# A change to a kernel

A Trainium2 kernel in raw Bass. Each change is traced through the code before it is run; then its result is given, and at the end why.

## The reference

~~~python
import numpy as np
import jax
import jax.numpy as jnp
def _softmax(x, axis=-1):
    return jax.nn.softmax(x, axis=axis)
def _gelu(x):
    return jax.nn.gelu(x, approximate=True)
def _silu(x):
    return jax.nn.silu(x)
def _sigmoid(x):
    return jax.nn.sigmoid(x)
def _layernorm(x, axis=-1, eps=1e-05):
    m = jnp.mean(x, axis=axis, keepdims=True)
    v = jnp.var(x, axis=axis, keepdims=True)
    return (x - m) / jnp.sqrt(v + eps)
def _scatter_add(tgt, idx, src, axis=0):
    return tgt.at[idx].add(src)
def _segment_sum(src, seg, n):
    return jax.ops.segment_sum(src, seg, n)
kernel_name = 'mk_seq_postln_d1_jaxref_r8_ede411'
def setup_inputs(seed: int=0):
    np.random.seed(seed)
    _w = jnp.asarray
    def _L0_attn_setup():
        import jax, jax.numpy as jnp
        import numpy as np
        IN_FEATURES = 256
        HEAD_NUM = 64
        D = IN_FEATURES // HEAD_NUM
        SCALE = float(np.sqrt(D))
        key = jax.random.key(seed)
        ks = jax.random.split(key, 9)
        F = IN_FEATURES
        x = jax.random.normal(ks[0], (4, 128, F), dtype=jnp.float32)
        w = lambda k: jax.random.normal(k, (F, F), dtype=jnp.float32) * 0.02
        b = lambda k: jax.random.normal(k, (F,), dtype=jnp.float32) * 0.01
        return {'x': x, 'Wq': w(ks[1]), 'bq': b(ks[2]), 'Wk': w(ks[3]), 'bk': b(ks[4]), 'Wv': w(ks[5]), 'bv': b(ks[6]), 'Wo': w(ks[7]), 'bo': b(ks[8])}
    _L0_attn_in = _L0_attn_setup()
    def _L0_ffn_setup():
        import jax, jax.numpy as jnp
        import numpy as np
        GROUP_SIZE = 64
        def ternary_quant(w_fp32, g=GROUP_SIZE):
            w = w_fp32.astype(jnp.bfloat16)
            w_g = w.reshape(-1, g)
            scale = jnp.clip(jnp.mean(jnp.abs(w_g), axis=-1, keepdims=True), 1e-08, None)
            q = jnp.clip(jnp.round(w_g / scale), -1, 1)
            w_hat = (q * scale).reshape(w.shape)
            return w + jax.lax.stop_gradient(w_hat - w)
        def rms_norm(x):
            eps = jnp.finfo(x.dtype).eps.astype(jnp.float32)
            xf = x.astype(jnp.float32)
            inv = jax.lax.rsqrt(jnp.mean(xf * xf, axis=-1, keepdims=True) + eps)
            return (xf * inv).astype(x.dtype)
        key = jax.random.key(seed)
        k1, k2, k3 = jax.random.split(key, 3)
        B, S, D = (2, 256, 256)
        H = 4 * D
        x = jax.random.normal(k1, (B, S, D), dtype=jnp.float32).astype(jnp.bfloat16)
        w_gate_up = jax.random.normal(k2, (2 * H, D), dtype=jnp.float32) * 0.02
        w_proj = jax.random.normal(k3, (D, H), dtype=jnp.float32) * 0.02
        return {'x': x, 'w_gate_up': w_gate_up, 'w_proj': w_proj}
    _L0_ffn_in = _L0_ffn_setup()
    _d = {'L0_attn_x': _L0_attn_in['x'], 'L0_attn_Wq': _L0_attn_in['Wq'], 'L0_attn_bq': _L0_attn_in['bq'], 'L0_attn_Wk': _L0_attn_in['Wk'], 'L0_attn_bk': _L0_attn_in['bk'], 'L0_attn_Wv': _L0_attn_in['Wv'], 'L0_attn_bv': _L0_attn_in['bv'], 'L0_attn_Wo': _L0_attn_in['Wo'], 'L0_attn_bo': _L0_attn_in['bo'], 'L0_ffn_w_gate_up': _L0_ffn_in['w_gate_up'], 'L0_ffn_w_proj': _L0_ffn_in['w_proj']}
    _x0 = _d['L0_attn_x']
    _d['L0_attn_x'] = jax.random.normal(jax.random.fold_in(jax.random.key(seed), 1), (4, 256, 256), dtype=_x0.dtype)
    del _x0
    return _d
def reference(L0_attn_x, L0_attn_Wq, L0_attn_bq, L0_attn_Wk, L0_attn_bk, L0_attn_Wv, L0_attn_bv, L0_attn_Wo, L0_attn_bo, L0_ffn_w_gate_up, L0_ffn_w_proj):
    def _L0_attn_ref(x, Wq, bq, Wk, bk, Wv, bv, Wo, bo):
        import jax, jax.numpy as jnp
        import numpy as np
        IN_FEATURES = 256
        HEAD_NUM = 64
        D = IN_FEATURES // HEAD_NUM
        SCALE = float(np.sqrt(D))
        B, S, F = x.shape
        d = D
        h = F // d
        q = x @ Wq + bq
        k = x @ Wk + bk
        v = x @ Wv + bv
        def to_heads(t):
            return t.reshape(B, S, d, h).transpose(0, 2, 1, 3)
        q, k, v = (to_heads(q), to_heads(k), to_heads(v))
        scores = jnp.einsum('bdsh,bdth->bdst', q, k) / SCALE
        weights = jax.nn.softmax(scores, axis=-1)
        feats = jnp.einsum('bdst,bdth->bdsh', weights, v)
        feats = feats.transpose(0, 2, 1, 3).reshape(B, S, F)
        return feats @ Wo + bo
    def _L0_ffn_ref(x, w_gate_up, w_proj):
        import jax, jax.numpy as jnp
        import numpy as np
        GROUP_SIZE = 64
        def ternary_quant(w_fp32, g=GROUP_SIZE):
            w = w_fp32.astype(jnp.bfloat16)
            w_g = w.reshape(-1, g)
            scale = jnp.clip(jnp.mean(jnp.abs(w_g), axis=-1, keepdims=True), 1e-08, None)
            q = jnp.clip(jnp.round(w_g / scale), -1, 1)
            w_hat = (q * scale).reshape(w.shape)
            return w + jax.lax.stop_gradient(w_hat - w)
        def rms_norm(x):
            eps = jnp.finfo(x.dtype).eps.astype(jnp.float32)
            xf = x.astype(jnp.float32)
            inv = jax.lax.rsqrt(jnp.mean(xf * xf, axis=-1, keepdims=True) + eps)
            return (xf * inv).astype(x.dtype)
        wq_gu = ternary_quant(w_gate_up)
        gu = jnp.einsum('bsd,hd->bsh', x, wq_gu)
        gate, up = jnp.split(gu, 2, axis=-1)
        h = jax.nn.silu(gate) * up
        hn = rms_norm(h)
        wq_p = ternary_quant(w_proj)
        return jnp.einsum('bsh,dh->bsd', hn, wq_p)
    x = L0_attn_x
    x = _layernorm(x + _L0_attn_ref(x, L0_attn_Wq, L0_attn_bq, L0_attn_Wk, L0_attn_bk, L0_attn_Wv, L0_attn_bv, L0_attn_Wo, L0_attn_bo), axis=-1)
    x = _layernorm(x + _L0_ffn_ref(x, L0_ffn_w_gate_up, L0_ffn_w_proj), axis=-1)
    return x
_drawn_inputs = setup_inputs
def setup_inputs(seed=0):
    import zlib
    import numpy as np
    out = dict(_drawn_inputs(seed))
    spreads = {}
    factors = {'L0_attn_Wq': 8.0,
     'L0_attn_bq': 8.0,
     'L0_attn_Wk': 8.0,
     'L0_attn_bk': 64.0,
     'L0_attn_Wv': 7.458,
     'L0_attn_bv': 8.0,
     'L0_attn_Wo': 6.632,
     'L0_attn_bo': 26.852}
    for name, (base, spread) in spreads.items():
        noise = np.random.default_rng([zlib.crc32(name.encode()), seed]).standard_normal(out[name].shape)
        drawn = base * np.exp(spread * noise) if base else spread * noise
        out[name] = jnp.asarray(drawn.astype(out[name].dtype))
    for name, factor in factors.items():
        out[name] = (out[name] * factor).astype(out[name].dtype)
    return out
~~~

## The kernel

This version passes the check below. Parts that the changes do not touch are left out, as marked.

~~~python
from contextlib import ExitStack
import numpy as np
import concourse.bass as bass
from concourse import mybir
ALU = mybir.AluOpType
ACT = mybir.ActivationFunctionType
AX_X = mybir.AxisListType.X
F32 = mybir.dt.float32
F32R = mybir.dt.float32r
BF16 = mybir.dt.bfloat16
U16 = mybir.dt.uint16
P = 128
BANK = 512
LN_EPS = 1e-5
RMS_EPS = float(np.finfo(np.float32).eps)
SCALE_FLOOR = 1e-8
GROUP = 64
SIGN_BIT, MAGNITUDE_BITS, BF16_TWO = 0x8000, 0x7FFF, 0x4000
def post_norm_layer(nc: bass.Bass, x, xT, wq, bq, wk, bk, wv, bv, wo, bo, w_gu, w_proj, out):
    B, S, F = x.shape
    ROWS = B * S
    TILES = ROWS // P
    FK = F // P
    ST = S // P
    HEADS = 4
    HD = F // HEADS
    STEPS = B * HEADS
    GU_CHUNKS = w_gu.shape[1]
    PR_CHUNKS = w_proj.shape[1] * F // BANK
    CHUNKS = GU_CHUNKS + PR_CHUNKS
    H = GU_CHUNKS * BANK // FK // 2
    HK = H // P
    HJ = H // BANK
    SCORE_SCALE = 1.0 / float(np.sqrt(HEADS))
    with ExitStack() as ctx:
        def sb(name, shape, dt):
            return ctx.enter_context(nc.sbuf_tensor(name, shape, dt))
        def sem(name):
            return ctx.enter_context(nc.semaphore(name))
        x_T = sb("x_T", [P, FK, ROWS], F32)
        x_rows = sb("x_rows", [P, TILES, F], F32)
# ... lines 42 to 44 left out
        bv_s = sb("bv_s", [P, 2, F], F32)
        bo_s = sb("bo_s", [P, 2, F], F32)
# ... lines 47 to 53 stand in the diff
        x1_rows = sb("x1_rows", [P, TILES, F], F32)
        x1T_hi = sb("x1T_hi", [P, FK, ROWS], F32R)
        x1T_lo = sb("x1T_lo", [P, FK, ROWS], F32R)
        neg_max = sb("neg_max", [P, STEPS, ST], F32)
        row_sum = sb("row_sum", [P, STEPS, ST], F32)
        inv_sum = sb("inv_sum", [P, STEPS, ST], F32)
        w_raw = sb("w_raw", [P, GU_CHUNKS, BANK], F32)
# ... lines 61 to 68 stand in the diff
        half_pow = sb("half_pow", [P, 2], F32)
        ln1_stats = sb("ln1_stats", [P, TILES, 6], F32)
        ln1_mv = sb("ln1_mv", [P, TILES, 2], F32)
        ln1_ve = sb("ln1_ve", [P, TILES], F32)
        ln1_rstd = sb("ln1_rstd", [P, TILES], F32)
        h = q_T[:, :, :].rearrange("p a (j n) -> p a j n", j=HJ)
# ... lines 75 to 86 left out
        bank = [ctx.enter_context(nc.psum_tensor(f"bank{i}", [P, BANK], F32)) for i in range(8)]
        proj_bank = bank[0:2]
        score_bank = bank[2:4]
        trans_bank = bank[4:6]
# ... lines 91 to 93 left out
        in_xT = [sem("in_xT0"), sem("in_xT1")]
        in_wq, in_wk, in_wv, in_wo = sem("in_wq"), sem("in_wk"), sem("in_wv"), sem("in_wo")
        in_bias = sem("in_bias")
        in_bv, in_bo, in_x = sem("in_bv"), sem("in_bo"), sem("in_x")
        in_w = [sem(f"in_w{i}") for i in range(3)]
        consts = sem("consts")
        mean_ready = sem("mean_ready")
        bq_ready = sem("bq_ready")
        xbo_ready = sem("xbo_ready")
        proj_ready = sem("proj_ready")
        qk_ready = sem("qk_ready")
        v_ready = sem("v_ready")
        scores_ready = sem("scores_ready")
        max_ready = sem("max_ready")
        exp_done = sem("exp_done")
# ... lines 109 to 116 stand in the diff
        x1_pre_ready = sem("x1_pre_ready")
        ln1_seq = sem("ln1_seq")
        ln1_pow = sem("ln1_pow")
        x1_ready = sem("x1_ready")
        x1T_ready = sem("x1T_ready")
        x1T_hi_ready = sem("x1T_hi_ready")
# ... lines 123 to 128 stand in the diff
        ste_seq = sem("ste_seq")
        w_final = sem("w_final")
# ... lines 131 to 137 left out
        hT_lo_ready = sem("hT_lo_ready")
        y_ready = sem("y_ready")
        rms_seq = sem("rms_seq")
        rms_pow = sem("rms_pow")
        z_ready = sem("z_ready")
        ln2_seq = sem("ln2_seq")
# ... lines 144 to 166 stand in the diff
            return freed[use_of(kind, half, ct)][1]
        block = ctx.enter_context(nc.Block())
        @block.sync
        def _(sp):
            halfs = [slice(0, ROWS // 2), slice(ROWS // 2, ROWS)]
            sp.dma_start(x_T[:, :, halfs[0]], xT[:, :, halfs[0]]).then_inc(in_xT[0], 16)
# ... lines 173 to 191 left out
        def _(act):
# ... lines 193 to 196 left out
            def take_qk(p):
                kind, half, ct = uses[p]
                act.wait_ge(proj_ready, p + 1)
                cols = slice(half * BANK, half * BANK + BANK)
                if kind == "q":
                    act.activation(q_T[:, ct, cols], proj_bank[p % 2][:, :], ACT.Identity,
                                   bias=bq_half[:, ct:ct + 1], scale=SCORE_SCALE).then_inc(qk_ready, 1)
                else:
                    act.activation(k_T[:, ct, cols], proj_bank[p % 2][:, :], ACT.Identity,
# ... lines 206 to 215 stand in the diff
                act.wait_ge(pt_ready, n + 1)
# ... lines 217 to 223 stand in the diff
                    act.wait_ge(attn_ready, b - 1)
                act.copy(feats_T[:, b % 2, :, :].rearrange("p k s -> p (k s)"),
                         feat_bank[:, :]).then_inc(feats_ready, 1)
            def split_x1T(b):
# ... lines 228 to 257 stand in the diff
                    act.wait_ge(hT_ready, 2 * (i - 2) + j + 1)
                    act.wait_ge(sq_ready, i - 1)
                act.activation(h[:, i % 2, j, :], proj_bank[j][:, :], ACT.Silu).then_inc(silu_done, 1)
            def squares(i):
                act.wait_ge(h_ready, 2 * i + 2)
                if i >= 1:
                    act.wait_ge(sq_ready, i)
                act.activation(h_square[:, :], h[:, i % 2, :, :].rearrange("p j n -> p (j n)"),
                               ACT.Square, accum_out=sq_sum[:, i:i + 1]).then_inc(sq_ready, 1)
            def split_hT(i, j):
                act.wait_ge(hT_ready, 2 * i + j + 1)
# ... lines 269 to 284 stand in the diff
            dve.wait_ge(mean_ready, 1)
            for g in range(P // GROUP):
                part = slice(g * GROUP, (g + 1) * GROUP)
                dve.memset(group_mean[part, part], 1.0 / GROUP).then_inc(mean_ready, 1)
            dve.wait_ge(in_bias, 32)
            dve.tensor_scalar(bq_half[:, :], bq_s[:, :], SCORE_SCALE, None, ALU.mult).then_inc(bq_ready, 1)
            def take_v(p):
                _, half, i = uses[p]
                t = half * (TILES // 2) + 2 * i
                dve.wait_ge(proj_ready, p + 1)
                dve.wait_ge(in_bv, 32)
                dve.tensor_tensor(v_rows[:, t:t + 2, :].rearrange("p t n -> p (t n)"), proj_bank[p % 2][:, :],
                                  bv_s[:, :, :].rearrange("p t n -> p (t n)"), ALU.add).then_inc(v_ready, 1)
            def row_max(n):
                dve.wait_ge(scores_ready, n + 1)
                dve.tensor_reduce(neg_max[:, n, :], score_bank[n % 2][:, :].rearrange("p (t s) -> p t s", t=ST),
                                  AX_X, ALU.max, negate=True).then_inc(max_ready, 1)
            def normalise(n):
                dve.wait_ge(exp_done, 2 * n + 2)
# ... lines 304 to 339 stand in the diff
                dve.wait_ge(xbo_ready, b + 1)
                if b >= 1:
                    dve.wait_ge(x1_ready, ST * b)
                dve.tensor_tensor(x1_pre[:, :, :].rearrange("p t n -> p (t n)"), attn_bank[:, :],
                                  x_rows[:, b * ST:(b + 1) * ST, :].rearrange("p t n -> p (t n)"),
                                  ALU.add).then_inc(x1_pre_ready, 1)
                dve.wait_ge(x1_pre_ready, b + 1)
                for st, t in enumerate(ts):
                    dve.bn_stats(ln1_stats[:, t, :], x1_pre[:, st, :]).then_inc(ln1_seq, 1)
# ... lines 349 to 354 left out
            def norm1_apply(b):
                dve.wait_ge(ln1_pow, b + 1)
                for st in range(ST):
                    t = b * ST + st
                    dve.tensor_scalar(x1_rows[:, t, :], x1_pre[:, st, :], ln1_mv[:, t, 0:1],
                                      ln1_rstd[:, t:t + 1], ALU.subtract, ALU.mult).then_inc(x1_ready, 1)
            def split_x1T(b):
                dve.wait_ge(x1T_hi_ready, b + 1)
                dve.tensor_tensor(x1T_lo[:, :, b * S:(b + 1) * S],
# ... lines 364 to 394 stand in the diff
                dve.tensor_tensor(h[:, i % 2, j, :], score_bank[j][:, :], h[:, i % 2, j, :],
                                  ALU.mult).then_inc(h_ready, 1)
            def split_hT(i, j):
                dve.wait_ge(hT_hi_ready, 2 * i + j + 1)
                if i >= 2:
                    dve.wait_ge(y_ready, i - 1)
                dve.tensor_tensor(hT_lo[:, i % 2, j, :], trans_bank[j][:, :],
                                  hT_hi[:, i % 2, j, :].bitcast(F32), ALU.subtract).then_inc(hT_lo_ready, 1)
            def mean_square(i):
                dve.wait_ge(sq_ready, i + 1)
                dve.tensor_scalar(rms_ve[:, i:i + 1], sq_sum[:, i:i + 1], 1.0 / H, RMS_EPS,
                                  ALU.mult, ALU.add).then_inc(rms_seq, 1)
            def norm2(i):
# ... lines 408 to 411 left out
                dve.scalar_tensor_tensor(out=z[:, i % 2, :], in0=y_bank[i % 2][:, 0:F],
                                         scalar=rms_inv[:, i:i + 1], in1=x1_rows[:, i, :],
                                         op0=ALU.mult, op1=ALU.add).then_inc(z_ready, 1)
# ... lines 415 to 419 left out
                dve.tensor_scalar(ln2_ve[:, i:i + 1], ln2_mv[:, i, 1:2], LN_EPS, None,
                                  ALU.add).then_inc(ln2_seq, 1)
            def norm2_apply(i):
# ... lines 423 to 442 stand in the diff
            pool.memset(half_pow[:, :], -0.5).then_inc(consts, 1)
            pool.wait_ge(consts, 2)
            pool.affine_select(out=ident[:, :], in_=ident[:, :], compare_op=ALU.not_equal, fill=1.0,
                               base=0, pattern=[[-1, P]], channel_multiplier=1).then_inc(consts, 1)
# ... lines 447 to 473 stand in the diff
                pool.wait_ge(rms_seq, i + 1)
                pool.tensor_tensor(rms_inv[:, i:i + 1], rms_ve[:, i:i + 1], half_pow[:, 0:1],
# ... lines 476 to 480 left out
            pool.wait_ge(ln2_seq, 3 * TILES)
# ... lines 482 to 484 left out
        def _(pe):
            def fill_bank(p):
                kind, a, i = uses[p]
                if p >= 2:
# ... lines 489 to 495 stand in the diff
                        t = a * (TILES // 2) + 2 * i + u
                        for k in range(FK):
                            last = pe.matmul(ps[:, u * F:(u + 1) * F], x_T[:, k, t * P:(t + 1) * P],
                                             wv_s[:, k, :], start=(k == 0), stop=(k == FK - 1))
                else:
                    w = wq_s if kind == "q" else wk_s
                    for k in range(FK):
                        last = pe.matmul(ps[:, :], w[:, k, i * P:(i + 1) * P],
                                         x_T[:, k, a * BANK:(a + 1) * BANK], start=(k == 0), stop=(k == FK - 1))
                last.then_inc(proj_ready, 1)
            def scores(n):
                b, hd = n // HEADS, n % HEADS
                half, ct = b // 2, hd // 2
                part = slice(HD * (hd % 2), HD * (hd % 2) + HD)
                pe.wait_ge(qk_ready, qk_value("k", half, ct))
                if n >= 2:
                    pe.wait_ge(exp_done, 2 * (n - 1))
                for st in range(ST):
                    last = pe.matmul(score_bank[n % 2][:, st * S:(st + 1) * S],
                                     q_T[part, ct, b * S + st * P:b * S + (st + 1) * P],
                                     k_T[part, ct, b * S:(b + 1) * S], start=True, stop=True)
                last.then_inc(scores_ready, 1)
# ... lines 518 to 533 stand in the diff
                for k in range(ST):
                    for u in range(2):
                        col = (2 * ct + u) * HD
                        last = pe.matmul(feat_bank[u * HD:(u + 1) * HD, ct * S:(ct + 1) * S],
                                         v_rows[:, b * ST + k, col:col + HD], probs_T[:, (2 * m + u) % 4, k, :],
                                         start=(k == 0), stop=(k == ST - 1))
                last.then_inc(pv_done, 1)
            def attention_out(b):
                pe.wait_ge(feats_ready, b + 1)
                if b == 0:
                    pe.wait_ge(in_wo, 16)
                else:
                    pe.wait_ge(x1T_lo_ready, b)
                for st in range(ST):
                    for k in range(FK):
                        last = pe.matmul(attn_bank[:, st * F:(st + 1) * F],
                                         feats_T[:, b % 2, k, st * P:(st + 1) * P], wo_s[:, k, :],
                                         start=(k == 0), stop=(k == FK - 1))
                last.then_inc(attn_ready, 1)
            def transpose_x1(b):
                pe.wait_ge(x1_ready, ST * (b + 1))
                for k in range(FK):
                    for st in range(ST):
                        last = pe.transpose(attn_bank[:, k * S + st * P:k * S + (st + 1) * P],
                                            x1_rows[:, b * ST + st, k * P:(k + 1) * P], ident[:, :])
                last.then_inc(x1T_ready, 1)
            def gate_up(i, j):
                b = i // ST
# ... lines 562 to 570 stand in the diff
                        pe.wait_ge(silu_done, 2 * (i - 1) + j + 1)
                    else:
                        pe.wait_ge(h_ready, 2 * (i - 1) + j + 1)
                    for k in range(FK):
                        for part in (x1T_lo, x1T_hi):
                            last = pe.matmul(ps[:, :], part[:, k, i * P:(i + 1) * P],
                                             w_fin[:, 4 * j + 2 * gu + k, :],
                                             start=(k == 0 and part is x1T_lo),
                                             stop=(k == FK - 1 and part is x1T_hi))
                    last.then_inc(ready, 1)
            def transpose_h(i, j):
                pe.wait_ge(h_ready, 2 * i + j + 1)
# ... lines 583 to 642 stand in the diff
    return float(np.uint32(bits).view(np.float32))
SCALE_FLOOR_BF16 = _bf16(SCALE_FLOOR)
def kernel(L0_attn_x, L0_attn_Wq, L0_attn_bq, L0_attn_Wk, L0_attn_bk, L0_attn_Wv, L0_attn_bv, L0_attn_Wo,
# ... lines 646 to 651 left out
    B, S, F = x.shape
    xT = _np.ascontiguousarray(x.reshape(B * S, F // 128, 128).transpose(2, 1, 0))
    gu = _np.asarray(L0_ffn_w_gate_up)
    H = gu.shape[0] // 2
    gu = gu.reshape(2, H // 512, 512, F // 128, 128).transpose(4, 1, 0, 3, 2)
    gu = _np.ascontiguousarray(gu.reshape(128, -1, 512))
    pr = _np.ascontiguousarray(_np.asarray(L0_ffn_w_proj).reshape(F, H // 128, 128).transpose(2, 1, 0))
# ... lines 659 to 669 left out
~~~

## The check

Each version is built for the chip and then run in the instruction-level simulator with its race detector on. The run must end, and the outputs must be finite and agree with the reference within bounds. A version can fail by a data race, a semaphore race, a deadlock, NaN or inf, wrong values, a read of memory that it has not written, or a refusal by the build. The simulator fills memory that was never written with NaN and refuses most reads of bytes that still belong to an earlier tile. The race detector takes semaphore waits and drains, with what follows from them, as order. Queue order serves between TensorE's matmuls and transposes, except in the row-tile case below; on another engine it does not order a compute instruction's write after an earlier compute instruction's read, whatever the distance. It also counts as data races, when nothing orders them, two engines on one PSUM bank and 32-partition quadrant, reads included; two matmuls from different row tiles of one tiling mode into one bank and quadrant; and two Pool instructions in which different Q7 cores both read or both write the same 16 partitions, the cores being counted from each operand's start partition. A wait on an engine's compute instruction covers its earlier compute instructions. Most reads of SBUF or PSUM bytes last written under another tensor's name are refused, padding included.

## Change 1, to the kernel above

~~~diff
--- before.py
+++ after.py
@@ -47,7 +47,7 @@
         q_T = sb("q_T", [P, FK, ROWS], F32)
         k_T = sb("k_T", [P, FK, ROWS], F32)
         v_rows = sb("v_rows", [P, TILES, F], F32)
-        probs = sb("probs", [P, 3, ST, S], F32)
+        probs = sb("probs", [P, 4, ST, S], F32)
         probs_T = sb("probs_T", [P, 4, ST, S], F32)
         feats_T = sb("feats_T", [P, 2, FK, S], F32)
         x1_pre = sb("x1_pre", [P, ST, F], F32)
@@ -61,8 +61,8 @@
         w_bf = sb("w_bf", [P, CHUNKS, BANK], BF16)
         w_abs = sb("w_abs", [P, CHUNKS, BANK], BF16)
         w_half = sb("w_half", [P, CHUNKS, BANK], BF16)
-        s_half = sb("s_half", [P, 2, BANK], BF16)
-        w_tern = sb("w_tern", [P, CHUNKS, BANK], BF16)
+        s_half = sb("s_half", [P, 2, 2, BANK], BF16)
+        w_tern = sb("w_tern", [P, 4, 2, BANK], BF16)
         w_fin = sb("w_fin", [P, CHUNKS, BANK], F32R)
         ident = sb("ident", [P, P], F32)
         group_mean = sb("group_mean", [P, P], BF16)
@@ -109,8 +109,7 @@
         inv_ready = sem("inv_ready")
         norm_done = sem("norm_done")
         pt_ready = sem("pt_ready")
-        pt_even = sem("pt_even")
-        pt_odd = sem("pt_odd")
+        pt_taken = sem("pt_taken")
         pv_done = sem("pv_done")
         feats_ready = sem("feats_ready")
         attn_ready = sem("attn_ready")
@@ -123,6 +122,7 @@
         x1T_lo_ready = sem("x1T_lo_ready")
         wb_ready = sem("wb_ready")
         bits_ready = sem("bits_ready")
+        scale_read = sem("scale_read")
         scale_ready = sem("scale_ready")
         mask_ready = sem("mask_ready")
         tern_ready = sem("tern_ready")
@@ -144,23 +144,22 @@
         ln2_pow = sem("ln2_pow")
         out_ready = sem("out_ready")
         stored = sem("stored")
-        groups = [(kind, half, i) for half in range(2)
-                  for kind, i in (("q", 0), ("k", 0), ("v", 0), ("q", 1), ("k", 1), ("v", 1))]
-        uses = groups[:6]
-        fill = {}
-        for n in range(1, STEPS):
-            new = []
-            if n <= 6:
-                new.append(groups[5 + n])
-            if n <= CHUNKS:
-                new.append(("scale", n - 1, 0))
-            fill[n] = list(range(len(uses), len(uses) + len(new)))
-            uses += new
+        PAIRS = CHUNKS // 2
+        plan = {-1: [("q", 0, 0), ("k", 0, 0)], 0: [("q", 0, 1)], 1: [("k", 0, 1)], 2: [("v", 0, 0)],
+                4: [("v", 0, 1)], 5: [("q", 1, 0)], 6: [("k", 1, 0)], 8: [("q", 1, 1)], 9: [("k", 1, 1)],
+                10: [("v", 1, 0)], 12: [("v", 1, 1)]}
+        MEAN_STEP = [3, 5, 7, 9, 11, 13]
+        for q, n in enumerate(MEAN_STEP):
+            plan[n] = plan.get(n, []) + [("scale", 2 * q, 0), ("scale", 2 * q + 1, 0)]
+        uses, fill = [], {}
+        for n in sorted(plan):
+            fill[n] = range(len(uses), len(uses) + len(plan[n]))
+            uses += plan[n]
         freed, counts = [], {"qk": 0, "v": 0, "scale": 0}
         for kind, _, _ in uses:
             which = "qk" if kind in "qk" else kind
             counts[which] += 1
-            freed.append(({"qk": qk_ready, "v": v_ready, "scale": scale_ready}[which], counts[which]))
+            freed.append(({"qk": qk_ready, "v": v_ready, "scale": scale_read}[which], counts[which]))
         def use_of(kind, a, i):
             return uses.index((kind, a, i))
         def qk_value(kind, half, ct):
@@ -206,10 +205,10 @@
                                    bias=bk_s[:, ct:ct + 1]).then_inc(qk_ready, 1)
             def exponentials(n):
                 act.wait_ge(max_ready, n + 1)
-                if n >= 3:
-                    act.wait_ge(pt_ready, n - 2)
+                if n >= 4:
+                    act.wait_ge(pt_ready, n - 3)
                 for st in range(ST):
-                    act.activation(probs[:, n % 3, st, :], score_bank[n % 2][:, st * S:(st + 1) * S],
+                    act.activation(probs[:, n % 4, st, :], score_bank[n % 2][:, st * S:(st + 1) * S],
                                    ACT.Exp, bias=neg_max[:, n, st:st + 1],
                                    accum_out=row_sum[:, n, st:st + 1]).then_inc(exp_done, 1)
             def take_pt(n):
@@ -217,7 +216,7 @@
                 if n >= 4:
                     act.wait_ge(pv_done, n // 2 - 1)
                 act.copy(probs_T[:, n % 4, :, :].rearrange("p k s -> p (k s)"),
-                         trans_bank[n % 2][:, :]).then_inc(pt_even, 1)
+                         trans_bank[n % 2][:, :]).then_inc(pt_taken, 1)
             def take_feats(b):
                 act.wait_ge(pv_done, 2 * b + 2)
                 if b >= 2:
@@ -228,30 +227,16 @@
                 act.wait_ge(x1T_ready, b + 1)
                 act.copy(x1T_hi[:, :, b * S:(b + 1) * S],
                          attn_bank[:, :].rearrange("p (k s) -> p k s", k=FK)).then_inc(x1T_hi_ready, 1)
-            def weights_bf16(c):
-                act.wait_ge(in_w[c // 4], 16)
-                act.copy(w_bf[:, c, :], w_raw[:, c % GU_CHUNKS, :]).then_inc(wb_ready, 1)
-            act.wait_ge(in_bias, 32)
-            act.wait_ge(bq_ready, 1)
-            for p in range(6):
-                if uses[p][0] in "qk":
-                    take_qk(p)
-                if p == 1:
-                    weights_bf16(0)
-            for n in range(STEPS + 4):
-                if n >= 2 and n % 2 == 0 and n - 2 < STEPS:
-                    take_pt(n - 2)
-                if n < STEPS:
-                    exponentials(n)
-                if n + 1 < CHUNKS:
-                    weights_bf16(n + 1)
-                for p in fill.get(n, ()):
-                    if uses[p][0] in "qk":
-                        take_qk(p)
-                if n >= 5 and (n - 5) % 4 == 0:
-                    take_feats((n - 5) // 4)
-                if n >= 8 and n % 4 == 0:
-                    split_x1T((n - 8) // 4)
+            def weights_bf16(q):
+                act.wait_ge(in_w[q // 2], 16)
+                c = 2 * q % GU_CHUNKS
+                act.copy(w_bf[:, 2 * q:2 * q + 2, :], w_raw[:, c:c + 2, :]).then_inc(wb_ready, 1)
+            def take_scale(p):
+                c = uses[p][1]
+                act.wait_ge(proj_ready, p + 1)
+                if c >= 4:
+                    act.wait_ge(tern_ready, c // 2 - 1)
+                act.mul(s_half[:, c // 2 % 2, c % 2, :], proj_bank[p % 2][:, :], 0.5).then_inc(scale_read, 1)
             def silu(i, j):
                 act.wait_ge(gate_ready, 2 * i + j + 1)
                 if i >= 2:
@@ -269,16 +254,44 @@
                 if i >= 2:
                     act.wait_ge(y_ready, i - 1)
                 act.copy(hT_hi[:, i % 2, j, :], trans_bank[j][:, :]).then_inc(hT_hi_ready, 1)
-            for i in range(TILES + 1):
-                for j in range(HJ):
-                    if i < TILES:
-                        silu(i, j)
-                    if i >= 1:
-                        split_hT(i - 1, j)
-                    if i == 0 and j == 0:
-                        split_x1T(B - 1)
-                if i < TILES:
-                    squares(i)
+            act.wait_ge(in_bias, 32)
+            act.wait_ge(bq_ready, 1)
+            for p in fill[-1]:
+                take_qk(p)
+            weights_bf16(0)
+            for n in range(STEPS + 2 * TILES + 1):
+                g = n - STEPS
+                if 0 <= n - 3 < STEPS - 2:
+                    take_pt(n - 3)
+                if g == 1:
+                    take_pt(STEPS - 1)
+                if n < STEPS:
+                    exponentials(n)
+                for p in fill.get(n - 1, ()):
+                    if uses[p][0] == "scale":
+                        take_scale(p)
+                for p in fill.get(n, ()):
+                    if uses[p][0] in "qk":
+                        take_qk(p)
+                for q in range(1, PAIRS):
+                    if n == MEAN_STEP[q] - 2:
+                        weights_bf16(q)
+                if n >= 7 and (n - 7) % 4 == 0 and (n - 7) // 4 < B - 1:
+                    take_feats((n - 7) // 4)
+                if g == 2:
+                    take_feats(B - 1)
+                if n >= 10 and (n - 10) % 4 == 0 and (n - 10) // 4 < B - 1:
+                    split_x1T((n - 10) // 4)
+                if n == STEPS + 5:
+                    split_x1T(B - 1)
+                if 0 <= g < 2 * TILES:
+                    silu(g // 2, g % 2)
+                if g == 0:
+                    take_pt(STEPS - 2)
+                if g >= 1:
+                    split_hT((g - 1) // 2, (g - 1) % 2)
+                if g >= 2 and g % 2 == 0:
+                    squares((g - 2) // 2)
         @block.vector
         def _(dve):
             dve.memset(group_mean[:, :], 0.0).then_inc(mean_ready, 1)
@@ -304,36 +317,35 @@
                 dve.reciprocal(inv_sum[:, n, :], row_sum[:, n, :]).then_inc(inv_ready, 1)
                 dve.wait_ge(inv_ready, n + 1)
                 for st in range(ST):
-                    pr = probs[:, n % 3, st, :]
+                    pr = probs[:, n % 4, st, :]
                     dve.tensor_scalar(pr, pr, inv_sum[:, n, st:st + 1], None, ALU.mult).then_inc(norm_done, 1)
-            def take_pt(n):
-                dve.wait_ge(pt_ready, n + 1)
-                if n >= 4:
-                    dve.wait_ge(pv_done, n // 2 - 1)
-                dve.tensor_copy(probs_T[:, n % 4, :, :].rearrange("p k s -> p (k s)"),
-                                trans_bank[n % 2][:, :]).then_inc(pt_odd, 1)
-            def weight_bits(c):
-                dve.wait_ge(wb_ready, c + 1)
-                wb = w_bf[:, c, :]
-                dve.tensor_scalar(w_abs[:, c, :].bitcast(U16), wb.bitcast(U16), MAGNITUDE_BITS, None,
-                                  ALU.bitwise_and).then_inc(bits_ready, 1)
-                dve.wait_ge(bits_ready, 3 * c + 1)
-                dve.tensor_scalar(w_half[:, c, :], w_abs[:, c, :], 0.5, None, ALU.mult).then_inc(bits_ready, 1)
-                dve.tensor_scalar(wb.bitcast(U16), wb.bitcast(U16), SIGN_BIT, BF16_TWO,
-                                  ALU.bitwise_and, ALU.bitwise_or).then_inc(bits_ready, 1)
-            def ternary(c):
-                p = use_of("scale", c, 0)
-                dve.wait_ge(proj_ready, p + 1)
-                if c >= 2:
-                    dve.wait_ge(tern_ready, c - 1)
-                dve.tensor_scalar(s_half[:, c % 2, :], proj_bank[p % 2][:, :], SCALE_FLOOR_BF16, 0.5,
-                                  ALU.max, ALU.mult).then_inc(scale_ready, 1)
-                dve.wait_ge(scale_ready, c + 1)
-                dve.tensor_tensor(w_tern[:, c, :], w_abs[:, c, :], s_half[:, c % 2, :],
-                                  ALU.is_gt).then_inc(mask_ready, 1)
-                dve.wait_ge(mask_ready, c + 1)
-                dve.tensor_tensor(w_tern[:, c, :], w_tern[:, c, :], s_half[:, c % 2, :],
-                                  ALU.mult).then_inc(tern_ready, 1)
+            def weight_bits(q, part):
+                cs = slice(2 * q, 2 * q + 2)
+                wb = w_bf[:, cs, :]
+                if part == 0:
+                    dve.wait_ge(wb_ready, q + 1)
+                    dve.tensor_scalar(w_abs[:, cs, :].bitcast(U16), wb.bitcast(U16), MAGNITUDE_BITS, None,
+                                      ALU.bitwise_and).then_inc(bits_ready, 1)
+                elif part == 1:
+                    dve.wait_ge(bits_ready, 3 * q + 1)
+                    dve.tensor_scalar(wb.bitcast(U16), wb.bitcast(U16), SIGN_BIT, BF16_TWO,
+                                      ALU.bitwise_and, ALU.bitwise_or).then_inc(bits_ready, 1)
+                    dve.tensor_scalar(w_half[:, cs, :], w_abs[:, cs, :], 0.5, None,
+                                      ALU.mult).then_inc(bits_ready, 1)
+            def ternary(q, part):
+                cs = slice(2 * q, 2 * q + 2)
+                sh, t = s_half[:, q % 2, :, :], w_tern[:, q % 4, :, :]
+                if part == 0:
+                    dve.wait_ge(scale_read, 2 * q + 2)
+                    dve.tensor_scalar(sh, sh, SCALE_FLOOR_BF16 / 2, None, ALU.max).then_inc(scale_ready, 1)
+                elif part == 1:
+                    dve.wait_ge(scale_ready, q + 1)
+                    if q >= 4:
+                        dve.wait_ge(w_final, q - 3)
+                    dve.tensor_tensor(t, w_abs[:, cs, :], sh, ALU.is_gt).then_inc(mask_ready, 1)
+                else:
+                    dve.wait_ge(mask_ready, q + 1)
+                    dve.tensor_tensor(t, t, sh, ALU.mult).then_inc(tern_ready, 1)
             def norm1(b):
                 ts = range(b * ST, (b + 1) * ST)
                 dve.wait_ge(attn_ready, b + 1)
@@ -364,31 +376,6 @@
                                   attn_bank[:, :].rearrange("p (k s) -> p k s", k=FK),
                                   x1T_hi[:, :, b * S:(b + 1) * S].bitcast(F32),
                                   ALU.subtract).then_inc(x1T_lo_ready, 1)
-            for p in range(6):
-                if uses[p][0] == "v":
-                    take_v(p)
-                if p == 3:
-                    weight_bits(0)
-            for n in range(STEPS + 4):
-                if n < STEPS:
-                    row_max(n)
-                if n >= 2 and n % 2 == 1 and n - 2 < STEPS:
-                    take_pt(n - 2)
-                if 1 <= n <= CHUNKS:
-                    ternary(n - 1)
-                if n + 1 < CHUNKS:
-                    weight_bits(n + 1)
-                for p in fill.get(n, ()):
-                    if uses[p][0] == "v":
-                        take_v(p)
-                if n >= 6 and (n - 6) % 4 == 0:
-                    norm1((n - 6) // 4)
-                if n < STEPS:
-                    normalise(n)
-                if n >= 7 and (n - 7) % 4 == 0:
-                    norm1_apply((n - 7) // 4)
-                if n >= 8 and n % 4 == 0:
-                    split_x1T((n - 8) // 4)
             def gated(i, j):
                 dve.wait_ge(silu_done, 2 * i + j + 1)
                 dve.wait_ge(up_ready, 2 * i + j + 1)
@@ -423,20 +410,54 @@
                 dve.wait_ge(ln2_pow, i + 1)
                 dve.tensor_scalar(out_rows[:, i, :], z[:, i % 2, :], ln2_mv[:, i, 0:1], ln2_rstd[:, i:i + 1],
                                   ALU.subtract, ALU.mult).then_inc(out_ready, 1)
-            for i in range(TILES + 2):
-                for j in range(HJ):
-                    if i < TILES:
-                        gated(i, j)
-                    if i == 0 and j == 0:
-                        split_x1T(B - 1)
-                    if 1 <= i <= TILES:
-                        split_hT(i - 1, j)
-                    if j == 0 and i >= 2:
-                        norm2(i - 2)
-                    if j == 1 and i >= 2:
-                        norm2_apply(i - 2)
-                if i < TILES:
-                    mean_square(i)
+            weight_bits(0, 0)
+            for n in range(STEPS + 2 * TILES + 4):
+                g = n - STEPS
+                tern = [q for q in range(PAIRS) if n == MEAN_STEP[q] + 2]
+                bits = [q for q in range(PAIRS) if n == MEAN_STEP[q] - 1]
+                if n < STEPS:
+                    row_max(n)
+                if n == 0:
+                    weight_bits(0, 1)
+                if 0 <= g < 2 * TILES:
+                    gated(g // 2, g % 2)
+                for q in tern:
+                    ternary(q, 0)
+                for q in bits:
+                    if q:
+                        weight_bits(q, 0)
+                for q in tern:
+                    ternary(q, 1)
+                for p in fill.get(n - 1, ()):
+                    if uses[p][0] == "v":
+                        take_v(p)
+                if n >= 8 and n % 4 == 0 and n // 4 - 2 < B - 1:
+                    norm1(n // 4 - 2)
+                if n == STEPS + 3:
+                    norm1(B - 1)
+                if n < STEPS:
+                    normalise(n)
+                for q in bits:
+                    if q:
+                        weight_bits(q, 1)
+                for q in tern:
+                    ternary(q, 2)
+                if n >= 9 and (n - 9) % 4 == 0 and (n - 9) // 4 < B - 1:
+                    norm1_apply((n - 9) // 4)
+                if n == STEPS + 3:
+                    norm1_apply(B - 1)
+                if n >= 10 and (n - 10) % 4 == 0 and (n - 10) // 4 < B - 1:
+                    split_x1T((n - 10) // 4)
+                if n == STEPS + 5:
+                    split_x1T(B - 1)
+                if 1 <= g <= 2 * TILES:
+                    split_hT((g - 1) // 2, (g - 1) % 2)
+                if g >= 2 and g % 2 == 0 and g // 2 - 1 < TILES:
+                    mean_square(g // 2 - 1)
+                if g >= 4 and g % 2 == 0 and g // 2 - 2 < TILES:
+                    norm2(g // 2 - 2)
+                if g >= 5 and g % 2 == 1 and (g - 5) // 2 < TILES:
+                    norm2_apply((g - 5) // 2)
         @block.gpsimd
         def _(pool):
             pool.memset(ident[:, :], 0.0).then_inc(consts, 1)
@@ -447,27 +468,34 @@
             def add_bo(b):
                 xs = x_rows[:, b * ST:(b + 1) * ST, :]
                 pool.tensor_tensor(xs, xs, bo_s[:, :, :], ALU.add).then_inc(xbo_ready, 1)
-            def straight_through(c):
-                t = w_tern[:, c, :]
-                pool.wait_ge(tern_ready, c + 1)
-                pool.wait_ge(bits_ready, 3 * c + 3)
-                pool.tensor_tensor(t, t, w_half[:, c, :], ALU.subtract).then_inc(ste_seq, 1)
-                pool.wait_ge(ste_seq, 2 * c + 1)
-                pool.tensor_tensor(t, t, w_half[:, c, :], ALU.add).then_inc(ste_seq, 1)
-                pool.wait_ge(ste_seq, 2 * c + 2)
-                pool.tensor_tensor(w_fin[:, c, :], t, w_bf[:, c, :], ALU.mult).then_inc(w_final, 1)
+            def straight_through(q, part):
+                cs = slice(2 * q, 2 * q + 2)
+                t = w_tern[:, q % 4, :, :]
+                if part == 0:
+                    pool.wait_ge(tern_ready, q + 1)
+                    pool.wait_ge(bits_ready, 3 * q + 3)
+                    pool.tensor_tensor(t, t, w_half[:, cs, :], ALU.subtract).then_inc(ste_seq, 1)
+                elif part == 1:
+                    pool.wait_ge(ste_seq, 2 * q + 1)
+                    pool.tensor_tensor(t, t, w_half[:, cs, :], ALU.add).then_inc(ste_seq, 1)
+                else:
+                    pool.wait_ge(ste_seq, 2 * q + 2)
+                    pool.tensor_tensor(w_fin[:, cs, :], t, w_bf[:, cs, :], ALU.mult).then_inc(w_final, 1)
             def ln1_power(b):
                 pool.wait_ge(ln1_seq, 5 * b + 5)
                 pool.tensor_tensor(ln1_rstd[:, b * ST:(b + 1) * ST], ln1_ve[:, b * ST:(b + 1) * ST],
                                    half_pow[:, 0:ST], ALU.pow).then_inc(ln1_pow, 1)
             pool.wait_ge(in_x, 16)
             pool.wait_ge(in_bo, 32)
-            for c in range(CHUNKS):
-                if c < B:
-                    add_bo(c)
-                if c % 4 == 2 and c >= 6:
-                    ln1_power((c - 6) // 4)
-                straight_through(c)
+            add_bo(0)
+            for q in range(PAIRS):
+                straight_through(q, 0)
+                straight_through(q, 1)
+                if q % 2 == 0 and q >= 2:
+                    ln1_power(q // 2 - 1)
+                straight_through(q, 2)
+                if q + 1 < B:
+                    add_bo(q + 1)
             for b in range(2, B):
                 ln1_power(b)
             for i in range(TILES):
@@ -489,7 +517,7 @@
                     pe.wait_ge(*freed[p - 2])
                 ps = proj_bank[p % 2]
                 if kind == "scale":
-                    pe.wait_ge(bits_ready, 3 * a + 1)
+                    pe.wait_ge(bits_ready, 3 * (a // 2) + 1)
                     last = pe.matmul(ps[:, :], group_mean[:, :], w_abs[:, a, :], start=True, stop=True)
                 elif kind == "v":
                     for u in range(2):
@@ -518,16 +546,15 @@
             def transposes(n):
                 pe.wait_ge(norm_done, 2 * n + 2)
                 if n >= 2:
-                    pe.wait_ge(pt_odd if n % 2 else pt_even, n // 2)
+                    pe.wait_ge(pt_taken, n - 1)
                 for k in range(ST):
                     for st in range(ST):
                         last = pe.transpose(trans_bank[n % 2][:, k * S + st * P:k * S + (st + 1) * P],
-                                            probs[:, n % 3, st, k * P:(k + 1) * P], ident[:, :])
+                                            probs[:, n % 4, st, k * P:(k + 1) * P], ident[:, :])
                 last.then_inc(pt_ready, 1)
             def weighted_values(m):
                 b, ct = m // 2, m % 2
-                pe.wait_ge(pt_even, m + 1)
-                pe.wait_ge(pt_odd, m + 1)
+                pe.wait_ge(pt_taken, 2 * m + 2)
                 pe.wait_ge(v_ready, b + 1)
                 if ct == 0 and b >= 1:
                     pe.wait_ge(feats_ready, b)
@@ -562,9 +589,9 @@
                 pe.wait_ge(x1T_lo_ready, b + 1)
                 for gu, ps, ready in ((0, proj_bank[j], gate_ready), (1, score_bank[j], up_ready)):
                     if i == 0:
-                        pe.wait_ge(w_final, 4 * j + 2 * gu + 2)
+                        pe.wait_ge(w_final, 2 * j + gu + 1)
                         if gu == 0:
-                            pe.wait_ge(scale_ready, CHUNKS)
+                            pe.wait_ge(scale_read, CHUNKS)
                         else:
                             pe.wait_ge(exp_done, 2 * STEPS)
                     elif gu == 0:
@@ -583,60 +610,73 @@
                 if i >= 1:
                     pe.wait_ge(hT_lo_ready, 2 * (i - 1) + j + 1)
                 else:
-                    pe.wait_ge(pt_odd if j else pt_even, STEPS // 2)
+                    pe.wait_ge(pt_taken, STEPS - 1 + j)
                 for u in range(BANK // P):
                     last = pe.transpose(trans_bank[j][:, u * P:(u + 1) * P], h[:, i % 2, j, u * P:(u + 1) * P],
                                         ident[:, :])
                 last.then_inc(hT_ready, 1)
-            def down(i):
-                if i >= 2:
+            def down(i, j):
+                if j == 0 and i >= 2:
                     pe.wait_ge(z_ready, i - 1)
-                for k in range(HK):
-                    j, u = divmod(k, BANK // P)
-                    if u == 0:
-                        pe.wait_ge(hT_lo_ready, 2 * i + j + 1)
-                    if i == 0 and k % 2 == 0:
-                        pe.wait_ge(w_final, GU_CHUNKS + k // 2 + 1)
+                elif j == 0:
+                    pe.wait_ge(*((feats_ready, B), (x1T_lo_ready, B))[i])
+                pe.wait_ge(hT_lo_ready, 2 * i + j + 1)
+                for u in range(BANK // P):
+                    k = j * (BANK // P) + u
+                    if i == 0 and k % 4 == 0:
+                        pe.wait_ge(w_final, GU_CHUNKS // 2 + k // 4 + 1)
                     for part in (hT_lo, hT_hi):
                         last = pe.matmul(y_bank[i % 2][:, 0:F], part[:, i % 2, j, u * P:(u + 1) * P],
                                          w_fin[:, GU_CHUNKS + k // 2, (k % 2) * F:(k % 2 + 1) * F],
                                          start=(k == 0 and part is hT_lo), stop=(k == HK - 1 and part is hT_hi))
-                last.then_inc(y_ready, 1)
+                if j == HJ - 1:
+                    last.then_inc(y_ready, 1)
             pe.wait_ge(in_xT[0], 16)
             pe.wait_ge(in_wq, 16)
-            for p in range(6):
+            for p in fill[-1]:
                 if p == 1:
                     pe.wait_ge(in_wk, 16)
-                if p == 2:
-                    pe.wait_ge(in_wv, 16)
                 fill_bank(p)
-            pe.wait_ge(consts, 3)
-            pe.wait_ge(mean_ready, 1 + P // GROUP)
-            for n in range(STEPS + 4):
+            for n in range(STEPS + 2 * TILES + 2):
+                g = n - STEPS
                 if n < STEPS:
                     scores(n)
-                if n >= 3 and n % 2 == 1 and (n - 3) // 2 < STEPS // 2:
-                    weighted_values((n - 3) // 2)
-                if n == 1:
-                    pe.wait_ge(in_xT[1], 16)
+                if 0 <= g < 2 * TILES:
+                    gate_up(g // 2, g % 2)
                 for p in fill.get(n, ()):
+                    if p == use_of("v", 0, 0):
+                        pe.wait_ge(in_wv, 16)
+                    if p == use_of("q", 1, 0):
+                        pe.wait_ge(in_xT[1], 16)
+                    if p == use_of("scale", 0, 0):
+                        pe.wait_ge(mean_ready, 1 + P // GROUP)
                     fill_bank(p)
-                if n >= 6 and (n - 6) % 4 == 0:
-                    attention_out((n - 6) // 4)
-                if 1 <= n <= STEPS:
-                    transposes(n - 1)
-                if n >= 8 and n % 4 == 0:
-                    transpose_x1((n - 8) // 4)
-            for i in range(TILES + 1):
-                for j in range(HJ):
-                    if i < TILES:
-                        gate_up(i, j)
-                    if i == 0 and j == 0:
-                        transpose_x1(B - 1)
-                    if i >= 1:
-                        transpose_h(i - 1, j)
-                if i >= 1:
-                    down(i - 1)
+                if n == 2:
+                    pe.wait_ge(consts, 3)
+                if 0 <= n - 2 < STEPS and n - 2 != STEPS - 1:
+                    transposes(n - 2)
+                if g == 0:
+                    transposes(STEPS - 1)
+                if n >= 4 and n % 2 == 0 and n // 2 - 2 < STEPS // 2 - 1:
+                    weighted_values(n // 2 - 2)
+                if g == 1:
+                    weighted_values(STEPS // 2 - 1)
+                if n >= 7 and (n - 7) % 4 == 0 and (n - 7) // 4 < B - 1:
+                    attention_out((n - 7) // 4)
+                if g == 2:
+                    attention_out(B - 1)
+                if n >= 9 and (n - 9) % 4 == 0 and (n - 9) // 4 < B - 1:
+                    transpose_x1((n - 9) // 4)
+                if g == 4:
+                    transpose_x1(B - 1)
+                if 1 <= g <= 2 * TILES:
+                    transpose_h((g - 1) // 2, (g - 1) % 2)
+                if g >= 2 and g % 2 == 0 and g != 4:
+                    down(g // 2 - 1, 0)
+                if g == 5:
+                    down(1, 0)
+                if g >= 3 and g % 2 == 1:
+                    down((g - 3) // 2, 1)
 def _bf16(value):
     bits = int(np.float32(value).view(np.uint32))
     bits = (bits + 0x7FFF + ((bits >> 16) & 1)) & 0xFFFF0000
~~~

### Trace

1. Hunks in order.
 - `probs` gains a slot; `s_half` becomes pairs; `w_tern` becomes a ring of four pairs.
 - `pt_even`/`pt_odd` become `pt_taken`; `scale_read` is added.
 - `plan`, `MEAN_STEP`, `uses`, `fill` and `freed` are rebuilt.
 - ACT: `exponentials` uses slot n % 4, ACT takes every transpose, `weights_bf16` works on pairs, `take_scale` is new, one merged loop.
 - DVE: `take_pt` is removed, `weight_bits` and `ternary` work on pairs in parts, merged loop.
 - Pool: `straight_through` on pairs, `add_bo` and `ln1_power` moved.
 - PE: new waits in `fill_bank`, `transposes`, `weighted_values`, `gate_up`, `transpose_h`; `down` is split by j; merged loop.

2. Sizes. B=4, TILES=8, STEPS=16, GU_CHUNKS=8, CHUNKS=12, PAIRS=6, HK=8, HJ=2. Per partition `probs` +2048 B, `s_half` +2048 B, `w_tern` 12288 to 8192 B, so the net is 0. Semaphores: two removed, two added. Space and count are unchanged.

3. Uses by hand: p0,1 = q00,k00; p2 q01; p3 k01; p4 v00; p5,6 scales 0,1; p7 v01; p8 q10; p9,10 scales 2,3; p11 k10; p12,13 scales 4,5; p14 q11; p15 k11; p16,17 scales 6,7; p18 v10; p19,20 scales 8,9; p21 v11; p22,23 scales 10,11. Scores(8) needs k10 (step 6) and scores(10) needs k11 (step 9). Weighted values 0, 2, 4, 6 at PE steps 4, 8, 12, 16 need v uses issued at 2, 4, 10, 12. All precede.

4. Does a three-use step deadlock on two banks? Step 5: p8 waits freed[6] (ACT step 4), p9 waits `v_ready` 2 (DVE step 5, after row_max(5) and ternary(0,1)), p10 waits q10's `qk_ready` (ACT step 5). Those need only PE work already issued. Step 9: p15 needs `scale_read` 6 (ACT 8), p16 needs q11 (ACT 8), p17 needs k11 (ACT 9). Step 13: p22 needs `scale_read` 10 (ACT 12), p23 needs `v_ready` 4 (DVE 13). No cycle.

5. Input waits moved: `in_wv` at p4, `in_xT[1]` at p8 (first half-1 use), `mean_ready` at p5, `consts` at step 2 before transposes(0). v01 reads tiles 2 and 3, inside half 0. Each read is still behind its wait.

6. Probs ring: `exponentials(4)` waits `pt_ready` 1, which is transposes(0), issued at PE step 2; exponentials(15) waits 12, issued at 13. ACT takes 0..13 at steps 3..16, 14 later in step 16, 15 at 17: ascending, so `pt_taken` n-1 in `transposes(n)` names the same bank's previous copy. Transposes(15) wants 14, given at the head of ACT step 16. Weighted_values(7) wants 16, given at the head of ACT step 17. `take_pt(14)` wants `pv_done` 6, from PE step 14.

7. Scale path. `take_scale` writes bf16(0.5*mean), then DVE takes max with half the floor. Halving is exact here, so the value equals the former max-then-halve. `s_half` slot 0 for chunk 4 waits `tern_ready` 1 (DVE 5 against ACT 8); chunk 10 waits 4 (DVE 11 against ACT 14). Ternary part 0 waits `scale_read` 2q+2, part 1 waits `scale_ready` q+1, part 2 waits `mask_ready` q+1.

8. `w_tern` slot 0 is reused at q=4: `dve.wait_ge(w_final, q - 3)` gives 1, which is Pool's last read of pair 0. Pair 5 waits 2. Shapes are [P,2,512] on all operands, and Pool touches SBUF only.

9. `weight_bits`: abs first, wait `bits_ready` 3q+1, then the in-place sign update and `w_half`. The mean matmul waits 3(a//2)+1, right for both chunks of a pair. Pool waits 3q+3. The in-place write follows a completed read.

10. `wb_ready` now ends at 6 instead of 12. Is the reload of `w_raw` slots 0..3 still ordered? The sync lines are left out. Freeing four chunks needs at most the old value 4, now met after pair 3 at ACT step 7, before pair 4 needs `in_w[2]` at step 9; a larger count cannot be read from the print.

11. Norm 1 and Pool. ln1_power(0) sits behind straight_through(2,1), needing `tern_ready` 3: DVE step 9 issues `ternary(2, 2)` before `norm1_apply(0)`. ln1_power(1) needs pair 4, ternary at DVE 13, again before apply(1). Powers 2 and 3 follow pair 5 (DVE 15), before applies at 17 and 19. `add_bo` 0..3 come early enough for norm1 at 8, 12, 16, 19.

12. Entry to the FFN, PE step 16: gate_up(0,0) waits `w_final` 1 and 2, `scale_read` 12, `exp_done` 32. Was v11's bank read? p23 waited on freed[21], so yes. `h` aliases `q_T`; silu(0,0) waits `gate_ready` 1, behind scores(15) on PE, so the old reads are ordered.

13. Step 18 is the tightest. PE: gate_up(1,0), attention_out(3) waiting `feats_ready` 4 and `x1T_lo_ready` 3, transpose_h(0,1), down(0,0). ACT: take_feats(3), split_x1T(2), silu(1,0), split_hT(0,1), squares(0). DVE: gated(1,0), split_x1T(2). gate_up is issued first, ACT reaches silu without new PE work, DVE then splits, PE proceeds. No cycle.

14. Steps 20 and 21: transpose_x1(3) wants `x1_ready` 8 (DVE 19). gate_up(2,1) precedes down(1,0) on PE; ACT splits before silu(2,1); DVE gates, then splits. down(1,0) waits `x1T_lo_ready` 4.

15. `down` halves: (0,0) waits `feats_ready` 4 and `w_final` 5 for chunks 8,9; (0,1) waits 6 for 10,11. Between them PE issues gate_up and transpose_h only, in banks 0 to 5. The Trainium skill's PSUM page says `first_mm` clears one bank's bits, so the open group survives provided `y_bank[0]` is the feature bank; its definition is left out, but the new waits fit that. Last trips: down(7,1) at g=17, norm2(7) at 18, apply(7) at 19, all inside the ranges.

16. Tail order. mean_square(1) at g=4 precedes norm2_apply(0) at g=5, and mean_square(2) follows at g=6: the old relative order, so the partly hidden Pool loop sees the same sequence. split_hT(2,0) waits `y_ready` 1 from g=3; silu(2,0) waits `sq_ready` 1 from g=2.

17. Weighing. No printed line yields a race, cycle or changed value. The riskiest new access is down(0,0) starting while batch 3's attention is unfinished; `pe.wait_ge(*((feats_ready, B), (x1T_lo_ready, B))[i])` closes it. Residual risk lies in the left-out sync waits and aliases. The forecast is a pass.

Verdict before the run: it passes the check (chance of passing: 86 in 100).

### Result

The version passed the check.

## Why change 1 passed

A near version gave wrong values:

~~~text
output 0 (4, 256, 256): relative error 1.110e+00 (under 2e-2 is asked for); farthest at (2, 174, 213): -2.5335521697998047 for 3.9501819610595703
~~~

From that version to this one:

~~~diff
--- before.py
+++ after.py
@@ -318,5 +318,5 @@
                 dve.wait_ge(inv_ready, n + 1)
                 for st in range(ST):
-                    pr = probs[:, n % 3, st, :]
+                    pr = probs[:, n % 4, st, :]
                     dve.tensor_scalar(pr, pr, inv_sum[:, n, st:st + 1], None, ALU.mult).then_inc(norm_done, 1)
             def weight_bits(q, part):
@@ -551,5 +551,5 @@
                     for st in range(ST):
                         last = pe.transpose(trans_bank[n % 2][:, k * S + st * P:k * S + (st + 1) * P],
-                                            probs[:, n % 3, st, k * P:(k + 1) * P], ident[:, :])
+                                            probs[:, n % 4, st, k * P:(k + 1) * P], ident[:, :])
                 last.then_inc(pt_ready, 1)
             def weighted_values(m):
~~~

The easiest break is the longer `probs` ring: one writer and two readers on three engines must name the same slot. `exponentials(n)` writes `probs[:, n % 4, st, :]`. `normalise` takes `pr = probs[:, n % 4, st, :]`, and `transposes` reads `probs[:, n % 4, st, k * P:(k + 1) * P]`. With them equal, `act.wait_ge(pt_ready, n - 3)` protects each reuse.

The near version keeps `n % 3` in both readers. Writer and readers then agree only for n = 0, 1, 2, 12, 13, 14. At n = 3 the exponentials go to slot 3, while `normalise(3)` scales slot 0, which holds step 0's already normalised weights, by step 3's `inv_sum`. At n = 6 `normalise` uses slot 0, filled by step 4. All these slots have been written under the name `probs`, so the values are finite and the message reports wrong values: -2.53 for 3.95, relative error 1.110. Its farthest element is in batch 2, whose steps 8 to 11 all mismatch.

The deciding rule comes from the code: every access to a ring must use the writer's modulus. In the kernel before the change all three used `n % 3` on three slots.

On a chip. No chip run of this version is shown, and a pass in the simulator leaves that open.

The trace in hindsight. The forecast was right. Step 6 was closest: it counted `pt_ready` 1 and 12 for slot reuse and followed `pt_taken`, but never compared the slot index in `normalise` and `transposes` with the writer's. Step 17 named `down(0,0)` as riskiest, which is not what the near version exposes. Step 10 on the `w_raw` reload rested on left-out sync lines, step 15 on the unseen definition of `y_bank`, and step 16 on a partly hidden Pool loop; the pass settles these doubts for the simulator only.

To carry over. When a ring buffer gains a slot, compare the modulus in every writer, in-place updater and reader as well as the reuse wait's count; a left-behind modulus can give finite wrong values.
